# A change to a kernel

A Trainium2 kernel in raw Bass. Each change is traced through the code before it is run; then its result is given, and at the end why.

## The inputs

From the reference program:

~~~python
kernel_name = 'mk_cond_resid_d2_seqx_r8_1b612b'
_drawn_inputs = setup_inputs
def setup_inputs(seed: int=0):
    np.random.seed(seed)
    _w = jnp.asarray
    def _rec_inputs():
        import jax
        import jax.numpy as jnp
        _rk = jax.random.key(seed)
        x = -0.000125 + 0.9999 * jax.random.normal(jax.random.fold_in(_rk, 1), (64, 32, 512), jnp.float32)
        _lenS = 32 - jax.random.randint(jax.random.fold_in(_rk, 7), (64,), 0, max(1, 32 // 4) + 1, jnp.int32)
        _lenS2 = 32 - jax.random.randint(jax.random.fold_in(_rk, 8), (64,), 0, max(1, 32 // 4) + 1, jnp.int32)
        condB_codebook = -0.0625 + 0.715345 * jax.random.normal(jax.random.fold_in(_rk, 11), (64,), jnp.float32)
        itok_B_0_15 = jax.random.randint(jax.random.fold_in(_rk, 12), (64,), 0, 16, jnp.int32)
        return (x, condB_codebook, itok_B_0_15)
    x, condB_codebook, itok_B_0_15 = _rec_inputs()
    def _L0_cond_setup():
        import jax, jax.numpy as jnp
        import numpy as np
        GROUP = 128
        LORA_ALPHA = 32.0
        LORA_RANK = 64
        key = jax.random.key(seed)
        k1, k2, k3, k4 = jax.random.split(key, 4)
        O, I = (512, 512)
        x = jax.random.normal(k1, (4, 256, I), dtype=jnp.float32)
        weight = jax.random.normal(k2, (O, I), dtype=jnp.float32) * 0.02
        wg = weight.reshape(O, I // GROUP, GROUP)
        scale_log = jnp.log(jnp.clip(jnp.max(jnp.abs(wg), axis=2, keepdims=True), 1e-05))
        codebook = jnp.array([-1.0, -0.25, 0.0, 1.0], dtype=jnp.float32)
        lora_A = jax.random.normal(k3, (LORA_RANK, I), dtype=jnp.float32) * 0.02
        lora_B = jax.random.normal(k4, (O, LORA_RANK), dtype=jnp.float32) * 0.02
        return {'x': x, 'weight': weight, 'scale_log': scale_log, 'codebook': codebook, 'lora_A': lora_A, 'lora_B': lora_B}
    _L0_cond_all = _L0_cond_setup()
    _L0_cond_in = {k: v for k, v in _L0_cond_all.items() if k in ('weight', 'scale_log', 'lora_A', 'lora_B')}
    del _L0_cond_all
    def _L1_cond_setup():
        import jax, jax.numpy as jnp
        import numpy as np
        B, C, T = (64, 32, 512)
        S, D = (16, 32)
        key = jax.random.key(seed)
        k1, k2, k3 = jax.random.split(key, 3)
        x = jax.random.normal(k1, (B, C, T), dtype=jnp.float32)
        condition = jax.random.randint(k2, (B,), 0, S, dtype=jnp.int64)
        bound = float(np.sqrt(6.0 / C))
        weights = jax.random.uniform(k3, (S, C, D), dtype=jnp.float32, minval=-bound, maxval=bound)
        return {'x': x, 'condition': condition, 'weights': weights}
    _L1_cond_all = _L1_cond_setup()
    _L1_cond_in = {k: v for k, v in _L1_cond_all.items() if k in ('weights',)}
    del _L1_cond_all
    return {'x': x, 'condB_codebook': condB_codebook, 'itok_B_0_15': itok_B_0_15, 'L0_cond_weight': _L0_cond_in['weight'], 'L0_cond_scale_log': _L0_cond_in['scale_log'], 'L0_cond_lora_A': _L0_cond_in['lora_A'], 'L0_cond_lora_B': _L0_cond_in['lora_B'], 'L1_cond_weights': _L1_cond_in['weights']}
def setup_inputs(seed=0):
    import zlib
    import numpy as np
    out = dict(_drawn_inputs(seed))
    spreads = {}
    factors = {}
    for name, (base, spread) in spreads.items():
        noise = np.random.default_rng([zlib.crc32(name.encode()), seed]).standard_normal(out[name].shape)
        drawn = base * np.exp(spread * noise) if base else spread * noise
        out[name] = jnp.asarray(drawn.astype(out[name].dtype))
    for name, factor in factors.items():
        out[name] = (out[name] * factor).astype(out[name].dtype)
    return out
~~~

## The kernel

This version passes the check below. Parts that the changes do not touch are left out, as marked.

~~~python
from contextlib import ExitStack
import concourse.bass as bass
from concourse import mybir
ALU = mybir.AluOpType
ACT = mybir.ActivationFunctionType
F32 = mybir.dt.float32
F32R = mybir.dt.float32r
I32 = mybir.dt.int32
AX_X = mybir.AxisListType.X
P = 128
BIG = 1.5e38
SLOTS = 8
# ... lines 13 to 16 left out
ROUND = 1.5 * 2.0 ** 23 + 127.0
EXP_COEFFS = [1 / 5040.0, 1 / 720.0, 1 / 120.0, 1 / 24.0, 1 / 6.0, 0.5, 1.0]
B, C, T, O, R, L, NE = 64, 32, 512, 512, 64, 64, 16
PB = P // C
RT = B * C // P
OC = O // P
G = T // P
PAIRS = RT // 2
HD = C // 2
KINDS = 2 * NE
# ... lines 27 to 43 stand in the diff
        def sb(name, shape, dt=F32):
            return ctx.enter_context(nc.sbuf_tensor(name, shape, dt))
        def sem(name):
            return ctx.enter_context(nc.semaphore(name))
        x_sb = sb("x_sb", [P, RT, T])
        w_sb = sb("w_sb", [P, OC, T])
        lora_sb = sb("lora_sb", [R, T + O])
        levels_sb = sb("levels_sb", [P, OC * G + L])
        la_sb = lora_sb[:, 0:T]
        lbt_sb = lora_sb[:, T:T + O]
        slog = levels_sb[:, 0:OC * G]
        cb_raw = levels_sb[:, OC * G:OC * G + L]
        tok_sb = sb("tok_sb", [KINDS, P], I32)
        kind_no = sb("kind_no", [KINDS, P], I32)
        chosen = sb("chosen", [KINDS + 2, P])
        halves = sb("halves", [KINDS + 2, HD * C])
        turned_pick = sb("turned_pick", [P, HD, 2, RT])
# ... lines 61 to 66 stand in the diff
        tree = sb("tree", [P, L + 1])
        used = sb("used", [P, L])
        unused = sb("unused", [P, L])
        level = sb("level", [P, L])
        held = sb("held", [P, L + 1])
        step = sb("step", [P, L])
        slot_step = sb("slot_step", [P, L])
        step_up = sb("step_up", [P, L])
        key = sb("key", [P, L])
        match = sb("match", [P, SLOTS + 1, L])
        top = sb("top", [P, SLOTS])
        top_step = sb("top_step", [P, SLOTS])
        base = sb("base", [P, 1])
# ... lines 80 to 86 stand in the diff
        e_t = sb("e_t", [P, NSC])
        e_k = sb("e_k", [P, NSC])
        e_r = sb("e_r", [P, NSC])
        e_2k = sb("e_2k", [P, NSC])
        e_p = sb("e_p", [P, 2, NSC])
        scale = sb("scale", [P, OC, G])
        rscale = sb("rscale", [P, OC, G])
        delta = sb("delta", [P, OC, T])
# ... lines 95 to 101 stand in the diff
        search = sb("search", [P, 2, T])
        m_hi = sb("m_hi", [P, OC, T], F32R)
        m_lo = sb("m_lo", [P, OC, T], F32R)
        z_hi = sb("z_hi", [P, G, RT * P], F32R)
        z_lo = sb("z_lo", [P, G, RT * P], F32R)
        out_sb = x_sb
        ps = ctx.enter_context(nc.psum_tensor("ps", [P, N_BANKS, T], F32))
        lora_in = sem("lora_in")
        levels_in = sem("levels_in")
        warm_ready = sem("warm_ready")
        tok_in = sem("tok_in")
        w_in = [sem(f"w_in{u}") for u in range(OC)]
        x_in = [sem(f"x_in{i}") for i in range(PAIRS)]
        experts_in = sem("experts_in")
        last_rows_clear = sem("last_rows_clear")
        kinds_numbered = sem("kinds_numbered")
        diagonal_ready = sem("diagonal_ready")
# ... lines 119 to 125 stand in the diff
        ident_ready = sem("ident_ready")
        blocks_clear = sem("blocks_clear")
        minus_ready = sem("minus_ready")
        lora_ready = sem("lora_ready")
        delta_ready = sem("delta_ready")
        levels_counted = sem("levels_counted")
        scaled = sem("scaled")
        wg_ready = [sem(f"wg_ready{u}") for u in range(OC)]
        normed = [sem(f"normed{u}") for u in range(OC)]
        fixed_made = sem("fixed_made")
        identity_added = sem("identity_added")
        fixed_ready = sem("fixed_ready")
        eff_ready = sem("eff_ready")
        turned = sem("turned")
# ... lines 140 to 148 stand in the diff
        last_copied = sem("last_copied")
        stored = sem("stored")
        dve_step = sem("dve_step")
        search_step = sem("search_step")
        level_read = sem("level_read")
        HN = T // 2
        def z_banks(p):
            first = FIRST_Z_BANK + 2 * (p % Z_SLOTS)
            return slice(first, first + 2)
        def z_bank(r):
# ... lines 159 to 164 stand in the diff
            return blocks[q * C:(q + 1) * C, first:first + HALF_RT, q * C:(q + 1) * C
                          ].rearrange("p r (h d) -> p r h d", h=2)
        def turned_block(q, first):
            return turned_pick[q * C:(q + 1) * C, :, :, first:first + HALF_RT].rearrange("p d h r -> p r h d")
        turn_bank = ps[:, TURN_BANK].rearrange("p (g o) -> p g o", g=G)
        block = ctx.enter_context(nc.Block())
        @block.sync
        def _(sp):
            sp.dma_start(halves[0:KINDS], experts).then_inc(experts_in, 16)
            sp.dma_start(lora_sb[:], lora).then_inc(lora_in, 16)
            def load_x(i):
                sp.dma_start(x_sb[:, 2 * i:2 * i + 2], x_rows[:, 2 * i:2 * i + 2]).then_inc(x_in[i], 16)
            def load_w(u):
                sp.dma_start(w_sb[:, u], weight[u * P:(u + 1) * P]).then_inc(w_in[u], 16)
# ... lines 179 to 190 left out
            for n in range(N_OUT - 1):
                u, b = n // NB, n % NB
                sp.wait_ge(out_copied, n + 1)
                sp.dma_start(out[u * P:(u + 1) * P, b * T:(b + 1) * T], out_sb[:, n]).then_inc(stored, 16)
            for half in range(2):
                sp.wait_ge(last_copied, half + 1)
                at = (NB - 1) * T + half * HN
                sp.dma_start(out[(OC - 1) * P:OC * P, at:at + HN],
                             out_sb[:, N_OUT - 1, half * HN:(half + 1) * HN]).then_inc(stored, 16)
            sp.wait_ge(stored, 16 * (N_OUT + 1))
        @block.gpsimd
        def _(pool):
            nc.gpsimd.memset(ident[:], 0.0).then_inc(pool_step, 1)
            pool.wait_ge(pool_step, 1)
            nc.gpsimd.affine_select(out=ident[:], in_=ident[:], compare_op=ALU.not_equal, fill=1.0, base=0,
                                    pattern=[[-1, P]], channel_multiplier=1).then_inc(ident_ready, 1)
            nc.gpsimd.iota(kind_no[:].rearrange("k (q h r) -> k q h r", q=PB, h=2),
                           pattern=[[0, PB], [-NE, 2], [0, RT]], base=0, channel_multiplier=1
                           ).then_inc(kinds_numbered, 1)
            pool.wait_ge(ident_ready, 1)
            pool.wait_ge(kinds_numbered, 1)
            pool.wait_ge(last_rows_clear, 2)
            nc.gpsimd.affine_select(out=chosen[KINDS:].rearrange("k (q h r) -> k q h r", q=PB, h=2),
                                    in_=chosen[KINDS:].rearrange("k (q h r) -> k q h r", q=PB, h=2),
                                    compare_op=ALU.not_equal, fill=1.0, base=0,
                                    pattern=[[0, PB], [-1, 2], [0, RT]], channel_multiplier=1
                                    ).then_inc(diagonal_ready, 1)
            nc.gpsimd.affine_select(out=halves[KINDS:].rearrange("k (d c) -> k d c", c=C),
                                    in_=halves[KINDS:].rearrange("k (d c) -> k d c", c=C),
# ... lines 220 to 225 stand in the diff
                searched[0] += 1 + 4 * L + 2 * G
                pool.wait_ge(normed[u], 1)
                nc.gpsimd.memset(search[:, 1], 0.0).then_inc(search_step, 1)
                pool.wait_ge(search_step, first + 1)
                with pool.Fori(0, L) as k:
                    nc.gpsimd.tensor_copy(one_level[:, 0:1], tree[:, bass.ds(k, 1)]).then_inc(search_step, 1)
                    nc.gpsimd.tensor_copy(one_level[:, 1:2], step[:, bass.ds(k, 1)]).then_inc(search_step, 1)
                    pool.wait_ge(search_step, k * 4 + (first + 3))
                    pool.sem_inc(level_read, 1)
                    nc.gpsimd.tensor_scalar(search[:, 0], norm[:, u], one_level[:, 0:1], one_level[:, 1:2],
                                            ALU.is_gt, ALU.mult).then_inc(search_step, 1)
                    pool.wait_ge(search_step, k * 4 + (first + 4))
                    nc.gpsimd.tensor_tensor(search[:, 1], search[:, 1], search[:, 0], ALU.add
                                            ).then_inc(search_step, 1)
                    pool.wait_ge(search_step, k * 4 + (first + 5))
                    pool.sem_inc(level_read, 1)
                for g in range(G):
                    group = slice(g * P, (g + 1) * P)
                    nc.gpsimd.tensor_scalar(search[:, 0, group], search[:, 1, group], scale[:, u, g:g + 1], None,
                                            ALU.mult).then_inc(search_step, 1)
                pool.wait_ge(search_step, first + 1 + 4 * L + G)
                for g in range(G):
                    group = slice(g * P, (g + 1) * P)
# ... lines 249 to 269 stand in the diff
            act.dma_start(tok_sb[:], tokens.rearrange("(o n) -> o n", o=1).broadcast_to([KINDS, P])
                          ).then_inc(tok_in, 16)
            act.dma_start(levels_sb[:], levels).then_inc(levels_in, 16)
            act.wait_ge(ident_ready, 1)
            nc.scalar.activation(warm_sb[:], ident[:, 0:1], ACT.Copy).then_inc(warm, 1)
            nc.scalar.activation(minus_ident[:], ident[:], ACT.Copy, scale=-1.0).then_inc(minus_ready, 1)
# ... lines 276 to 312 stand in the diff
                                     ).then_inc(m_hi_ready, 1)
# ... lines 314 to 345 stand in the diff
                nc.tensor.matmul(ps[:, LORA_BANKS[u]], lbt_sb[:, u * P:(u + 1) * P], la_sb, start=True, stop=True
                                 ).then_inc(lora_ready, 1)
            def make_z(p):
# ... lines 349 to 373 stand in the diff
                else:
                    pe.wait_ge(m_lo_ready, u)
                for g in range(G):
# ... lines 377 to 434 stand in the diff
            def run(ins):
                done[0] += 1
                ins.then_inc(dve_step, 1)
                return done[0]
# ... lines 439 to 445 stand in the diff
            dve.wait_ge(kinds_numbered, 1)
            dve.wait_ge(tok_in, 16)
            V.tensor_tensor(chosen[0:KINDS], tok_sb[:], kind_no[:], ALU.is_equal).then_inc(chosen_ready, 1)
            dve.wait_ge(levels_in, 16)
            a = run(V.tensor_scalar(e_x[:], slog, -87.0, 88.0, ALU.max, ALU.min))
            b = run(V.tensor_reduce(cbmax[:, 0:1], cb_raw, AX_X, ALU.max, apply_absolute_value=True))
            need(a)
            a = run(V.tensor_scalar(e_t[:], e_x[:], LOG2E, ROUND, ALU.mult, ALU.add))
            need(b)
            b = run(V.tensor_scalar(cbmax[:, 1:2], cbmax[:, 0:1], 1e-8, None, ALU.max))
            need(a)
            a = run(V.tensor_scalar(e_k[:], e_t[:], ROUND, None, ALU.subtract))
            need(b)
            b = run(V.reciprocal(cbmax[:, 0:1], cbmax[:, 1:2]))
            need(a)
            a = run(V.scalar_tensor_tensor(e_r[:], e_k[:], -LN2_HI, e_x[:], ALU.mult, ALU.add))
            need(b)
            b = run(V.tensor_scalar(half_cb[:], cb_raw, cbmax[:, 0:1], 0.5, ALU.mult, ALU.mult))
            need(a)
            a = run(V.scalar_tensor_tensor(e_r[:], e_k[:], -LN2_LO, e_r[:], ALU.mult, ALU.add))
            run(V.memset(tree[:, 0:1], -BIG))
            run(V.memset(tree[:, L:L + 1], BIG))
            run(V.memset(held[:, 0:1], 0.0))
            need(b)
            b = run(V.tensor_tensor(tree[:, 1:L], half_cb[:, 0:L - 1], half_cb[:, 1:L], ALU.add))
            run(V.tensor_scalar(cb[:], cb_raw, cbmax[:, 0:1], None, ALU.mult))
            run(V.tensor_scalar(e_2k[:].bitcast(I32), e_t[:].bitcast(I32), 23, None, ALU.logical_shift_left))
            need(a)
            a = run(V.tensor_scalar(e_p[:, 0], e_r[:], EXP_COEFFS[0], None, ALU.mult))
            n_exp = 1
            s = L // 4
            while s >= 1:
                nodes, low, high = tree[:, s:L:2 * s], tree[:, 0:L:2 * s], tree[:, 2 * s:L + 1:2 * s]
                need(b)
                b = run(V.tensor_tensor(nodes, nodes, low, ALU.max))
                need(a)
                a = run(V.scalar_tensor_tensor(e_p[:, n_exp % 2], e_p[:, (n_exp - 1) % 2], EXP_COEFFS[n_exp],
                                               e_r[:], ALU.add, ALU.mult))
                n_exp += 1
                need(b)
                b = run(V.tensor_tensor(nodes, nodes, high, ALU.min))
                if s == L // 4:
# ... lines 488 to 497 stand in the diff
            need(a)
            a = run(V.scalar_tensor_tensor(e_p[:, n_exp % 2], e_p[:, (n_exp - 1) % 2], EXP_COEFFS[n_exp],
                                           e_r[:], ALU.add, ALU.mult))
            need(b)
            k1 = run(V.tensor_scalar(key[:], used[:], 2 * BIG, -BIG, ALU.mult, ALU.add))
            b = run(V.tensor_scalar(unused[:], used[:], -1.0, 1.0, ALU.mult, ALU.add))
            b2 = run(V.tensor_tensor(level[:], used[:], cb[:], ALU.mult))
            need(k1)
            k1 = run(V.tensor_tensor(key[:], key[:], tree[:, 0:L], ALU.min))
            c = run(V.tensor_reduce(count[:], used[:], AX_X, ALU.add))
            need(b2)
            b = run(V.tensor_tensor_scan(held[:, 1:L + 1], unused[:], level[:], 0.0, ALU.mult, ALU.add))
            need(k1)
# ... lines 511 to 516 stand in the diff
            a = run(V.scalar_tensor_tensor(scale_flat, e_p[:, n_exp % 2], 1.0, e_2k[:], ALU.add, ALU.mult))
            need(max(b, c))
            b = run(V.tensor_scalar(slot_step[:], step[:], few[:, 0:1], None, ALU.mult))
            need(a)
            V.reciprocal(rscale[:].rearrange("p u g -> p (u g)"), scale_flat).then_inc(scaled, 1)
            need(b)
            b = run(V.scalar_tensor_tensor(step_up[:], tree[:, 0:L], -BIG, slot_step[:], ALU.is_gt, ALU.mult))
            run(V.scalar_tensor_tensor(match[:, SLOTS], tree[:, 0:L], -BIG, slot_step[:], ALU.is_equal, ALU.mult,
# ... lines 525 to 536 stand in the diff
                dve.wait_ge(w_in[u], 16)
                dve.wait_ge(delta_ready, u + 1)
                V.tensor_tensor(wg[:, u], w_sb[:, u], delta[:, u], ALU.add).then_inc(wg_ready[u], 1)
            def normalize(u):
                dve.wait_ge(wg_ready[u], 1)
                dve.wait_ge(scaled, 1)
                V.tensor_tensor(norm[:, u].rearrange("p (g i) -> p g i", g=G),
# ... lines 544 to 573 stand in the diff
                need(a)
                for g in range(G):
# ... lines 576 to 592 stand in the diff
    from concourse.bass_utils import run_bass_kernel_spmd
    tokens = np.asarray(inputs["itok_B_0_15"]).reshape(RT, PB).T
    experts = np.asarray(inputs["L1_cond_weights"]).transpose(0, 2, 1).reshape(NE, 2, HD, C)
    scale_log = np.asarray(inputs["L0_cond_scale_log"]).reshape(OC, P, G).transpose(1, 0, 2).reshape(P, OC * G)
    codebook = np.broadcast_to(np.asarray(inputs["condB_codebook"]), (P, L))
    laid = {
        "x": np.asarray(inputs["x"]).reshape(B * C, T),
        "tokens": np.repeat(tokens[:, None], 2, axis=1).reshape(P),
        "weight": inputs["L0_cond_weight"],
        "levels": np.concatenate([scale_log, codebook], axis=1),
        "lora": np.concatenate([inputs["L0_cond_lora_A"], np.asarray(inputs["L0_cond_lora_B"]).T], axis=1),
# ... lines 604 to 614 left out
    return np.asarray(r.results[0]["out_0"]).T.reshape(B, C, O)
~~~

## The check

Each version is built for the chip and then run in the instruction-level simulator with its race detector on. The run must end, and the outputs must be finite and agree with the reference within bounds. A version can fail by a data race, a semaphore race, a deadlock, NaN or inf, wrong values, a read of memory that it has not written, or a refusal by the build. The simulator fills memory that was never written with NaN and refuses most reads of bytes that still belong to an earlier tile.

## Change 1, to the kernel above

~~~diff
--- before.py
+++ after.py
@@ -27,17 +27,20 @@
 NB = 4
 N_OUT = OC * NB
 WARM_UP = 6
-KEEP_WARM = 3
 HALF_RT = RT // 2
 TURN0_AFTER = 6
+CHAINS = 2
+LINKS = SLOTS // CHAINS
 N_BANKS = 8
 TURN_BANK = 0
 LORA_BANKS = (0, 1, 6, 7)
 PICK_BANK = 7
 Z_SLOTS = 3
 FIRST_Z_BANK = 2
-OUT_BANKS = (1, 2, 3, 4)
-LAST_BANKS = (6, 7)
+OUT_BANKS = (1, 6, 7, 2, 3, 4, 5)
+POOL_ROUNDS = (1, 2)
+POOL_LOW = (0, 1, 2, 3, 4, 5)
+PE_LOW = (6, 7)
 def build(nc, x, tokens, weight, levels, lora, experts, out):
     x_rows = x.rearrange("(r p) t -> p r t", p=P)
     with ExitStack() as ctx:
@@ -61,6 +64,7 @@
         blocks = sb("blocks", [P, RT, P])
         ident = sb("ident", [P, P])
         minus_ident = sb("minus_ident", [P, P], F32R)
+        one_w = sb("one_w", [P, P])
         cb = sb("cb", [P, L])
         half_cb = sb("half_cb", [P, L])
         cbmax = sb("cbmax", [P, 2])
@@ -80,7 +84,6 @@
         count = sb("count", [P, 1])
         few = sb("few", [P, 1])
         count_i = sb("count_i", [P, 1], I32)
-        warm_w = sb("warm_w", [P, P])
         warm_sb = sb("warm_sb", [P, 1])
         NSC = OC * G
         e_x = sb("e_x", [P, NSC])
@@ -95,7 +98,8 @@
         wg = sb("wg", [P, OC, T])
         norm = sb("norm", [P, OC, T])
         fixed = sb("fixed", [P, OC, T])
-        jump = sb("jump", [P, 3, T])
+        kept = sb("kept", [P, CHAINS, T])
+        raised = sb("raised", [P, CHAINS, T])
         acc = sb("acc", [P, T])
         eff = sb("eff", [P, 2, T])
         one_level = sb("one_level", [P, 2])
@@ -119,7 +123,8 @@
         chosen_ready = sem("chosen_ready")
         pick_ready = sem("pick_ready")
         pick_turned = sem("pick_turned")
-        blocks_ready = sem("blocks_ready")
+        act_blocks_ready = sem("act_blocks_ready")
+        pool_blocks_ready = sem("pool_blocks_ready")
         late_blocks_clear = sem("late_blocks_clear")
         late_blocks_ready = sem("late_blocks_ready")
         pool_step = sem("pool_step")
@@ -140,9 +145,13 @@
         m_hi_ready = sem("m_hi_ready")
         m_lo_ready = sem("m_lo_ready")
         z_ready = sem("z_ready")
-        z_hi_ready = sem("z_hi_ready")
-        z_less_hi = sem("z_less_hi")
-        z_lo_ready = sem("z_lo_ready")
+        z_kept = [sem(f"z_kept{p}") for p in range(PAIRS)]
+        z_hi_ready = [sem(f"z_hi_ready{p}") for p in range(PAIRS)]
+        z_less_hi = [sem(f"z_less_hi{p}") for p in range(PAIRS)]
+        z_lo_ready = [sem(f"z_lo_ready{p}") for p in range(PAIRS)]
+        slots_found = sem("slots_found")
+        link_cut = sem("link_cut")
+        link_raised = sem("link_raised")
         warm = sem("warm")
         out_ready = sem("out_ready")
         out_copied = sem("out_copied")
@@ -159,6 +168,10 @@
             return ps[:, FIRST_Z_BANK + 2 * (r // 2 % Z_SLOTS) + r % 2].rearrange("p (g n) -> p g n", g=G)
         def pair(zz, p):
             return zz[:, :, 2 * p * P:2 * (p + 1) * P].rearrange("t g (s n) -> t s g n", s=2)
+        def z_rows(p):
+            return x_sb[:, 2 * p:2 * p + 2]
+        def z_kept_rows(p):
+            return z_rows(p).rearrange("t s (g n) -> t s g n", g=G)
         def out_bank(n):
             return ps[:, OUT_BANKS[n % len(OUT_BANKS)]]
         def own_block(q, first):
@@ -220,6 +233,13 @@
                                     compare_op=ALU.not_equal, fill=1.0, base=0,
                                     pattern=[[1, HD], [-1, C]], channel_multiplier=HD).then_inc(diagonal_ready, 1)
             pool.wait_ge(diagonal_ready, 2)
+            pool.wait_ge(blocks_clear, 1)
+            pool.wait_ge(pick_turned, 1)
+            for q in (0, 1):
+                nc.gpsimd.tensor_copy(own_block(q, 0), turned_block(q, 0)).then_inc(pool_blocks_ready, 1)
+            pool.wait_ge(late_blocks_clear, 1)
+            for q in range(PB):
+                nc.gpsimd.tensor_copy(own_block(q, HALF_RT), turned_block(q, HALF_RT)).then_inc(late_blocks_ready, 1)
             searched = [0]
             def search_all(u):
                 first = searched[0]
@@ -249,21 +269,32 @@
                     nc.gpsimd.tensor_tensor(fixed[:, u, group], fixed[:, u, group], search[:, 0, group], ALU.add
                                             ).then_inc(search_step, 1)
                 pool.wait_ge(search_step, searched[0])
-            def complete(u):
-                pool.wait_ge(fixed_made, u + 1)
-                own = fixed[:, u, u * P:(u + 1) * P]
-                nc.gpsimd.tensor_tensor(own, own, ident[:], ALU.add).then_inc(identity_added, 1)
-                pool.wait_ge(identity_added, u + 1)
+            def round_z(p):
+                pool.wait_ge(z_kept[p], 1)
+                nc.gpsimd.tensor_copy(pair(z_hi, p), z_kept_rows(p)).then_inc(z_hi_ready[p], 1)
+            def low_z(p):
+                pool.wait_ge(z_kept[p], 1)
+                pool.wait_ge(z_hi_ready[p], 1)
+                nc.gpsimd.tensor_tensor(pair(z_lo, p), z_kept_rows(p), pair(z_hi, p).bitcast(F32), ALU.subtract
+                                        ).then_inc(z_lo_ready[p], 1)
+            pool.wait_ge(late_blocks_ready, PB)
             pool.wait_ge(levels_counted, 1)
             used_levels = pool.value_load(count_i[0:1, 0:1], min_val=1, max_val=L)
             with pool.If(used_levels > SLOTS + 1):
-                for u in range(OC):
-                    complete(u)
-                    search_all(u)
-                    pool.sem_inc(fixed_ready, 1)
+                pool.wait_ge(fixed_made, 1)
+                search_all(0)
+                pool.sem_inc(fixed_ready, 1)
             with pool.If(used_levels <= SLOTS + 1):
                 for u in range(OC):
-                    complete(u)
+                    pool.sem_inc(fixed_ready, 1)
+            for p in POOL_LOW:
+                if p in POOL_ROUNDS:
+                    round_z(p)
+                low_z(p)
+            with pool.If(used_levels > SLOTS + 1):
+                for u in range(1, OC):
+                    pool.wait_ge(fixed_made, u + 1)
+                    search_all(u)
                     pool.sem_inc(fixed_ready, 1)
         @block.scalar
         def _(act):
@@ -276,37 +307,38 @@
             nc.scalar.activation(blocks[:, HALF_RT:], ident[:].rearrange("p (o n) -> p o n", o=1
                                                                          ).broadcast_to([P, HALF_RT, P]),
                                  ACT.Copy, scale=0.0).then_inc(late_blocks_clear, 1)
-            def place_blocks(first):
-                for q in (2, 3):
-                    nc.scalar.activation(own_block(q, first), turned_block(q, first), ACT.Copy
-                                         ).then_inc(blocks_ready if first == 0 else late_blocks_ready, 1)
             def keep_delta(u):
                 act.wait_ge(lora_ready, u + 1)
                 nc.scalar.activation(delta[:, u], ps[:, LORA_BANKS[u]], ACT.Copy, scale=LORA_SCALE
                                      ).then_inc(delta_ready, 1)
             act.wait_ge(blocks_clear, 1)
-            act.wait_ge(late_blocks_clear, 1)
             act.wait_ge(pick_turned, 1)
-            place_blocks(0)
-            keep_delta(0)
-            place_blocks(HALF_RT)
-            for u in range(1, OC):
+            for q in (2, 3):
+                nc.scalar.activation(own_block(q, 0), turned_block(q, 0), ACT.Copy).then_inc(act_blocks_ready, 1)
+            for u in range(OC):
                 keep_delta(u)
-            def high_z(p):
+            def z_rows_in_psum(p):
+                return ps[:, z_banks(p)].rearrange("t s (g n) -> t s g n", g=G)
+            def keep_z(p):
                 act.wait_ge(z_ready, p + 1)
-                nc.scalar.activation(pair(z_hi, p), ps[:, z_banks(p)].rearrange("t s (g n) -> t s g n", g=G), ACT.Copy
-                                     ).then_inc(z_hi_ready, 1)
+                nc.scalar.activation(z_rows(p), ps[:, z_banks(p)], ACT.Copy).then_inc(z_kept[p], 1)
+            def round_z(p):
+                act.wait_ge(z_ready, p + 1)
+                nc.scalar.activation(pair(z_hi, p), z_rows_in_psum(p), ACT.Copy).then_inc(z_hi_ready[p], 1)
+            def round_kept_z(p):
+                act.wait_ge(z_kept[p], 1)
+                nc.scalar.activation(pair(z_hi, p), z_kept_rows(p), ACT.Copy).then_inc(z_hi_ready[p], 1)
             def low_z(p):
-                act.wait_ge(z_less_hi, p + 1)
-                nc.scalar.activation(pair(z_lo, p), ps[:, z_banks(p)].rearrange("t s (g n) -> t s g n", g=G), ACT.Copy
-                                     ).then_inc(z_lo_ready, 1)
-            def normalize(u):
-                act.wait_ge(scaled, 1)
-                act.wait_ge(wg_ready[u], 1)
-                for g in range(G):
-                    group = slice(g * P, (g + 1) * P)
-                    last = nc.scalar.activation(norm[:, u, group], wg[:, u, group], ACT.Copy, scale=rscale[:, u, g:g + 1])
-                last.then_inc(normed[u], 1)
+                act.wait_ge(z_less_hi[p], 1)
+                nc.scalar.activation(pair(z_lo, p), z_rows_in_psum(p), ACT.Copy).then_inc(z_lo_ready[p], 1)
+            links = [0]
+            def raise_links(i):
+                for chain in range(CHAINS):
+                    s = chain * LINKS + i
+                    links[0] += 1
+                    act.wait_ge(link_cut, links[0])
+                    nc.scalar.activation(raised[:, chain], kept[:, chain], ACT.Identity, bias=top_step[:, s:s + 1]
+                                         ).then_inc(link_raised, 1)
             def high_m(u):
                 act.wait_ge(turned, u + 1)
                 nc.scalar.activation(m_hi[:, u].rearrange("p (g o) -> p g o", g=G), turn_bank, ACT.Copy
@@ -314,32 +346,53 @@
             def copy_out(n):
                 act.wait_ge(out_ready, n + 1)
                 nc.scalar.activation(out_sb[:, n], out_bank(n), ACT.Copy).then_inc(out_copied, 1)
-            for p in range(PAIRS):
-                high_z(p)
-                if p > 0:
-                    low_z(p - 1)
-                if p == TURN0_AFTER:
-                    high_m(0)
-            low_z(PAIRS - 1)
-            for n in range(N_OUT - 1):
-                if n % NB == NB - 1:
-                    high_m(n // NB + 1)
-                copy_out(n)
-                if n == 0:
-                    normalize(2)
-                if n == NB:
-                    normalize(3)
+            keep_z(0)
+            round_z(0)
+            keep_z(1)
+            act.wait_ge(slots_found, SLOTS)
+            raise_links(1)
+            keep_z(2)
+            raise_links(2)
+            keep_z(3)
+            raise_links(3)
+            keep_z(4)
+            keep_z(5)
+            high_m(0)
+            round_z(6)
+            round_kept_z(3)
+            raise_links(1)
+            round_kept_z(4)
+            round_z(7)
+            raise_links(2)
+            round_kept_z(5)
+            low_z(6)
+            raise_links(3)
+            low_z(7)
+            copy_out(0)
+            copy_out(1)
+            high_m(1)
+            copy_out(2)
+            copy_out(3)
+            for u in range(1, OC - 1):
+                raise_links(1)
+                raise_links(2)
+                copy_out(u * NB)
+                raise_links(3)
+                copy_out(u * NB + 1)
+                copy_out(u * NB + 2)
+                high_m(u + 1)
+                copy_out(u * NB + 3)
+            for b in range(NB - 1):
+                copy_out((OC - 1) * NB + b)
             for half in range(2):
                 act.wait_ge(out_ready, N_OUT + half)
-                nc.scalar.activation(out_sb[:, N_OUT - 1, half * HN:(half + 1) * HN], ps[:, LAST_BANKS[half], 0:HN],
+                nc.scalar.activation(out_sb[:, N_OUT - 1, half * HN:(half + 1) * HN], out_bank(N_OUT - 1 + half)[:, 0:HN],
                                      ACT.Copy).then_inc(last_copied, 1)
         @block.tensor
         def _(pe):
-            def keep_warm(n):
-                for _ in range(n):
-                    nc.tensor.matmul(ps[:, FIRST_Z_BANK, 0:P], warm_w[:], warm_w[:], start=True, stop=True)
             pe.wait_ge(warm_ready, 1)
-            keep_warm(WARM_UP)
+            for _ in range(WARM_UP):
+                nc.tensor.matmul(ps[:, FIRST_Z_BANK, 0:P], one_w[:], one_w[:], start=True, stop=True)
             def lora(u):
                 if LORA_BANKS[u] == PICK_BANK:
                     pe.wait_ge(pick_turned, 1)
@@ -349,25 +402,28 @@
                 pe.wait_ge(x_in[p], 16)
                 if p == 0:
                     pe.wait_ge(blocks_clear, 1)
-                    pe.wait_ge(blocks_ready, PB)
+                    pe.wait_ge(act_blocks_ready, 2)
+                    pe.wait_ge(pool_blocks_ready, 2)
                 if p == PAIRS // 2:
                     pe.wait_ge(late_blocks_clear, 1)
                     pe.wait_ge(late_blocks_ready, PB)
                 if p == Z_SLOTS - 1:
                     pe.wait_ge(delta_ready, OC)
                 if p >= Z_SLOTS:
-                    pe.wait_ge(z_lo_ready, p - Z_SLOTS + 1)
+                    pe.wait_ge(z_kept[p - Z_SLOTS], 1)
+                    if p == Z_SLOTS:
+                        pe.wait_ge(z_hi_ready[0], 1)
                 for r in (2 * p, 2 * p + 1):
                     for g in range(G):
                         last = nc.tensor.matmul(z_bank(r)[:, g], x_sb[:, r, g * P:(g + 1) * P], blocks[:, r],
                                                 start=(g == 0), stop=False, skip_group_check=True)
                 last.then_inc(z_ready, 1)
             def less_high(p):
-                pe.wait_ge(z_hi_ready, p + 1)
+                pe.wait_ge(z_hi_ready[p], 1)
                 for r in (2 * p, 2 * p + 1):
                     last = nc.tensor.matmul(z_bank(r), minus_ident[:], z_hi[:, :, r * P:(r + 1) * P],
                                             start=False, stop=True, skip_group_check=True)
-                last.then_inc(z_less_hi, 1)
+                last.then_inc(z_less_hi[p], 1)
             def turn(u):
                 if u == 0:
                     pe.wait_ge(delta_ready, 1)
@@ -377,58 +433,78 @@
                     pe.wait_ge(eff_ready, u * G + g + 1)
                     last = nc.tensor.transpose(turn_bank[:, g, :], eff[:, u % 2, g * P:(g + 1) * P], ident[:])
                 last.then_inc(turned, 1)
-            def accumulate(dst, u, n_cols, next_u=None):
-                k = 0
-                for mm, zz in ((m_hi, z_lo), (m_hi, z_hi), (m_lo, z_hi)):
-                    if mm is m_lo:
-                        pe.wait_ge(m_lo_ready, u + 1)
-                        if next_u is not None:
-                            turn(next_u)
-                    for g in range(G):
-                        last = nc.tensor.matmul(dst, mm[:, u, g * P:(g + 1) * P], zz[:, g, n_cols],
-                                                start=(k == 0), stop=(k == 3 * G - 1))
-                        k += 1
-                last.then_inc(out_ready, 1)
-            def product(n):
-                u, b = n // NB, n % NB
-                pe.wait_ge(m_hi_ready, u + 1)
+            def add_pass(dst, mm, zz, u, n_cols, first=False, last=False):
+                for g in range(G):
+                    made = nc.tensor.matmul(dst, mm[:, u, g * P:(g + 1) * P], zz[:, g, n_cols],
+                                            start=first and g == 0, stop=last and g == G - 1)
+                if last:
+                    made.then_inc(out_ready, 1)
+            def columns(n):
+                return slice(n % NB * T, (n % NB + 1) * T)
+            def high_passes(n):
                 if n == 0:
                     pe.wait_ge(delta_ready, OC)
-                    pe.wait_ge(z_lo_ready, 2)
-                if n == 1:
-                    pe.wait_ge(z_lo_ready, PAIRS - 1)
-                if n == NB - 1:
-                    pe.wait_ge(z_lo_ready, PAIRS)
+                    pe.wait_ge(m_hi_ready, 1)
+                if n == 3:
+                    pe.wait_ge(z_lo_ready[6], 1)
+                for p in (2 * n, 2 * n + 1):
+                    pe.wait_ge(z_hi_ready[p], 1)
+                add_pass(out_bank(n), m_hi, z_hi, 0, columns(n), first=True)
+                pe.wait_ge(m_lo_ready, 1)
+                add_pass(out_bank(n), m_lo, z_hi, 0, columns(n))
+            def low_pass(n):
+                for p in (2 * n, 2 * n + 1):
+                    pe.wait_ge(z_lo_ready[p], 1)
+                add_pass(out_bank(n), m_hi, z_lo, 0, columns(n), last=True)
+            def product(n):
+                u = n // NB
+                pe.wait_ge(m_hi_ready, u + 1)
+                if n == NB + 1:
+                    pe.wait_ge(z_lo_ready[7], 1)
                 if n >= len(OUT_BANKS):
                     pe.wait_ge(out_copied, n - len(OUT_BANKS) + 1)
-                turns = b == NB - 1 and u + 1 < OC
-                accumulate(out_bank(n), u, slice(b * T, (b + 1) * T), u + 1 if turns else None)
+                add_pass(out_bank(n), m_hi, z_lo, u, columns(n), first=True)
+                add_pass(out_bank(n), m_hi, z_hi, u, columns(n))
+                pe.wait_ge(m_lo_ready, u + 1)
+                if n % NB == NB - 1 and u + 1 < OC:
+                    turn(u + 1)
+                add_pass(out_bank(n), m_lo, z_hi, u, columns(n), last=True)
+            def last_half(half):
+                u, first = OC - 1, (NB - 1) * T + half * HN
+                cols = slice(first, first + HN)
+                dst = out_bank(N_OUT - 1 + half)[:, 0:HN]
+                pe.wait_ge(out_copied, N_OUT - len(OUT_BANKS) + half)
+                add_pass(dst, m_hi, z_lo, u, cols, first=True)
+                add_pass(dst, m_hi, z_hi, u, cols)
+                add_pass(dst, m_lo, z_hi, u, cols, last=True)
             pe.wait_ge(diagonal_ready, 2)
             pe.wait_ge(experts_in, 16)
             pe.wait_ge(chosen_ready, 1)
             nc.tensor.matmul(ps[:, PICK_BANK], chosen[:], halves[:], start=True, stop=True).then_inc(pick_ready, 1)
-            keep_warm(KEEP_WARM)
             pe.wait_ge(lora_in, 16)
-            lora(0)
-            lora(1)
+            for u in range(OC):
+                lora(u)
             pe.wait_ge(ident_ready, 1)
             pe.wait_ge(minus_ready, 1)
             for p in range(PAIRS):
                 make_z(p)
-                if p == 0:
-                    lora(2)
-                    lora(3)
-                else:
-                    less_high(p - 1)
                 if p == TURN0_AFTER:
                     turn(0)
-            for n in range(N_OUT - 1):
+            high_passes(0)
+            less_high(6)
+            high_passes(1)
+            less_high(7)
+            low_pass(0)
+            low_pass(1)
+            high_passes(2)
+            high_passes(3)
+            turn(1)
+            low_pass(2)
+            low_pass(3)
+            for n in range(NB, N_OUT - 1):
                 product(n)
-                if n == 0:
-                    less_high(PAIRS - 1)
             for half in range(2):
-                at = (NB - 1) * T + half * HN
-                accumulate(ps[:, LAST_BANKS[half], 0:HN], OC - 1, slice(at, at + HN))
+                last_half(half)
         @block.vector
         def _(dve):
             done = [0]
@@ -439,7 +515,7 @@
             def need(n):
                 dve.wait_ge(dve_step, n)
             V = nc.vector
-            V.memset(warm_w[:], 0.0).then_inc(warm_ready, 1)
+            V.memset(one_w[:], 1.0).then_inc(warm_ready, 1)
             V.memset(chosen[KINDS:], 0.0).then_inc(last_rows_clear, 1)
             V.memset(halves[KINDS:], 0.0).then_inc(last_rows_clear, 1)
             V.memset(blocks[:, 0:HALF_RT], 0.0).then_inc(blocks_clear, 1)
@@ -488,10 +564,6 @@
                     dve.wait_ge(pick_ready, 1)
                     V.transpose(turned_pick[:].rearrange("p d h r -> p (d h r)"), ps[:, PICK_BANK]
                                 ).then_inc(pick_turned, 1)
-                    dve.wait_ge(blocks_clear, 1)
-                    dve.wait_ge(pick_turned, 1)
-                    for q in (0, 1):
-                        V.tensor_copy(own_block(q, 0), turned_block(q, 0)).then_inc(blocks_ready, 1)
                 s //= 2
             need(b)
             b = run(V.tensor_tensor(used[:], tree[:, 0:L], tree[:, 1:L + 1], ALU.is_lt))
@@ -511,6 +583,7 @@
             k1 = run(V.max(top[:], key[:]))
             need(c)
             c = run(V.tensor_scalar(few[:], count[:], float(SLOTS + 1), None, ALU.is_le))
+            V.tensor_copy(count_i[:], count[:]).then_inc(levels_counted, 1)
             need(b)
             b = run(V.tensor_tensor(step[:], held[:, 1:L + 1], held[:, 0:L], ALU.subtract))
             scale_flat = scale[:].rearrange("p u g -> p (u g)")
@@ -525,12 +598,8 @@
                                        accum_out=base[:]))
             need(max(b, k1))
             for s in range(SLOTS):
-                slots_known = run(V.scalar_tensor_tensor(match[:, s], key[:], top[:, s:s + 1], step_up[:],
-                                                         ALU.is_equal, ALU.mult, accum_out=top_step[:, s:s + 1]))
-            V.tensor_copy(count_i[:], count[:]).then_inc(levels_counted, 1)
-            dve.wait_ge(late_blocks_clear, 1)
-            for q in (0, 1):
-                V.tensor_copy(own_block(q, HALF_RT), turned_block(q, HALF_RT)).then_inc(late_blocks_ready, 1)
+                V.scalar_tensor_tensor(match[:, s], key[:], top[:, s:s + 1], step_up[:], ALU.is_equal, ALU.mult,
+                                       accum_out=top_step[:, s:s + 1]).then_inc(slots_found, 1)
             def of_groups(scales):
                 return scales.rearrange("p (g o) -> p g o", o=1).broadcast_to([P, G, P])
             def add_lora(u):
@@ -544,30 +613,44 @@
                                 wg[:, u].rearrange("p (g i) -> p g i", g=G), of_groups(rscale[:, u]), ALU.mult
                                 ).then_inc(normed[u], 1)
             def make_fixed(u):
-                V.scalar_tensor_tensor(fixed[:, u], delta[:, u], 2.0, w_sb[:, u], ALU.mult, ALU.add
-                                       ).then_inc(fixed_made, 1)
+                run(V.scalar_tensor_tensor(fixed[:, u], delta[:, u], 2.0, w_sb[:, u], ALU.mult, ALU.add))
+                return done[0]
+            def add_identity(u, made):
+                own = fixed[:, u, u * P:(u + 1) * P]
+                need(made)
+                V.tensor_tensor(own, own, ident[:], ALU.add).then_inc(fixed_made, 1)
             def low_m(u):
                 dve.wait_ge(m_hi_ready, u + 1)
                 V.tensor_tensor(m_lo[:, u].rearrange("p (g o) -> p g o", g=G), turn_bank,
                                 m_hi[:, u].bitcast(F32).rearrange("p (g o) -> p g o", g=G),
                                 ALU.subtract).then_inc(m_lo_ready, 1)
-            def quantize(u, between):
+            links = [0]
+            def cut_first(u, chain):
+                s = chain * LINKS
+                V.tensor_scalar(kept[:, chain], norm[:, u], top[:, s:s + 1], top_step[:, s:s + 1], ALU.is_gt, ALU.mult
+                                ).then_inc(link_cut, 1)
+            def cut_link(u, chain, i):
+                s = chain * LINKS + i
+                links[0] += 1
+                dve.wait_ge(link_raised, links[0])
+                made = V.scalar_tensor_tensor(kept[:, chain], norm[:, u], top[:, s:s + 1], raised[:, chain],
+                                              ALU.is_gt, ALU.mult)
+                if i < LINKS - 1:
+                    made.then_inc(link_cut, 1)
+                    return None
+                return run(made)
+            def start_chains(u):
                 dve.wait_ge(normed[u], 1)
-                def step_over(s):
-                    return run(V.tensor_scalar(jump[:, s % 3], norm[:, u], top[:, s:s + 1], top_step[:, s:s + 1],
-                                               ALU.is_gt, ALU.mult))
-                j = step_over(0)
-                ahead = step_over(1)
-                need(j)
-                a = run(V.scalar_tensor_tensor(acc[:], jump[:, 0], base[:, 0:1], norm[:, u], ALU.add, ALU.subtract))
-                for s in range(1, SLOTS):
-                    now = max(ahead, a)
-                    if s + 1 < SLOTS:
-                        ahead = step_over(s + 1)
-                    if s in between:
-                        between[s]()
-                    need(now)
-                    a = run(V.tensor_tensor(acc[:], acc[:], jump[:, s % 3], ALU.add))
+                for chain in range(CHAINS):
+                    cut_first(u, chain)
+            def cut_links(u, i):
+                return [cut_link(u, chain, i) for chain in range(CHAINS)]
+            def finish(u, cuts):
+                need(cuts[0])
+                a = run(V.scalar_tensor_tensor(acc[:], kept[:, 0], base[:, 0:1], norm[:, u], ALU.add, ALU.subtract))
+                need(max(a, cuts[1]))
+                a = run(V.tensor_tensor(acc[:], acc[:], kept[:, 1], ALU.add))
+                dve.wait_ge(fixed_made, u + 1)
                 dve.wait_ge(fixed_ready, u + 1)
                 if u >= 2:
                     dve.wait_ge(turned, u - 1)
@@ -576,17 +659,36 @@
                     group = slice(g * P, (g + 1) * P)
                     V.scalar_tensor_tensor(eff[:, u % 2, group], acc[:, group], scale[:, u, g:g + 1],
                                            fixed[:, u, group], ALU.mult, ALU.add).then_inc(eff_ready, 1)
+            dve.wait_ge(ident_ready, 1)
             add_lora(0)
             normalize(0)
-            need(slots_known)
-            quantize(0, {1: lambda: make_fixed(0)})
+            dve.wait_ge(slots_found, SLOTS)
+            start_chains(0)
+            made = make_fixed(0)
+            cut_links(0, 1)
+            add_identity(0, made)
+            cut_links(0, 2)
+            finish(0, cut_links(0, 3))
             add_lora(1)
             normalize(1)
-            make_fixed(1)
-            quantize(1, {1: lambda: low_m(0), 3: lambda: add_lora(2), 4: lambda: make_fixed(2)})
-            quantize(2, {2: lambda: low_m(1), 3: lambda: add_lora(3), 4: lambda: make_fixed(3)})
-            quantize(3, {2: lambda: low_m(2)})
-            low_m(3)
+            start_chains(1)
+            low_m(0)
+            made = make_fixed(1)
+            cut_links(1, 1)
+            add_identity(1, made)
+            cut_links(1, 2)
+            finish(1, cut_links(1, 3))
+            for u in range(2, OC):
+                add_lora(u)
+                normalize(u)
+                made = make_fixed(u)
+                start_chains(u)
+                add_identity(u, made)
+                cut_links(u, 1)
+                low_m(u - 1)
+                cut_links(u, 2)
+                finish(u, cut_links(u, 3))
+            low_m(OC - 1)
 def kernel(**inputs):
     import numpy as np
     import concourse.bacc as bacc
~~~

### Trace

1. Hunks in order.
 - Constants: `OUT_BANKS` becomes seven banks (1,6,7,2,3,4,5); `CHAINS=2`, `LINKS=4`; `POOL_LOW`, `POOL_ROUNDS`.
 - Buffers: `one_w` replaces `warm_w`; `kept` and `raised` (2×T each) replace `jump` (3×T).
 - Semaphores: `blocks_ready` splits into two; z semaphores become per-pair lists; `slots_found`, `link_cut`, `link_raised` are new.
 - Pool: copies blocks, rounds z pairs 1 and 2, makes low z 0..5, searches tile 0 before and tiles 1..3 after.
 - ScalarE: keeps z in `x_sb`, raises links.
 - PE: new pass order. VectorE: two chains, identity add.

2. Space. Added per partition: `kept` and `raised` 8 KiB, minus `jump` 6 KiB: +2 KiB. `one_w` equals `warm_w`. Visible large buffers: x_sb 32 tiles? RT = 64*32/128 = 16, T=512, so 32 KiB; w 8, lora 4, blocks 8, delta/wg/norm/fixed 8 each, search 4, m 16, z 2×32 KiB, halves 2 KiB. The sum is near 175 KiB, under the roughly 208 KiB the Trainium skill states. No refusal here.

3. Semaphore count. PAIRS=8, so three new lists plus one replacing three scalars: 32 in place of 3. The visible total stays near 100, below the 256 on the core, of which some are reserved.

4. Block placement on Pool. Quote `pool.wait_ge(pick_turned, 1)` then `tensor_copy(own_block(q,0), ...)` for q 0,1; ScalarE does q 2,3. PE waits `act_blocks_ready` 2 and `pool_blocks_ready` 2: matches. The late half is 4 copies by Pool after `late_blocks_clear`, PE waits `late_blocks_ready` PB=4. `late_blocks_clear` comes from ScalarE activation before its own waits, so it arrives. Operands are SBUF: legal.

5. Does the early ScalarE order deadlock? PE: pick, then lora(0..3). Lora banks 0,1,6,7; bank 7 waits `pick_turned`. VectorE issues the transpose at s == L//4 after `pick_ready`, independent of later things. ScalarE keep_delta 0..3 needs lora only. It closes.

6. z slots. Banks for pair p: 2+2*(p%3): pairs 0,3,6 in 2,3; 1,4,7 in 4,5; 2,5 in 6,7. Pair 2 waits `delta_ready` 4. Pair 3 waits `z_kept[0]` and `z_hi_ready[0]`: both PSUM readers of pair 0. Pairs 4 to 7 wait z_kept[1..4]. Pairs 1..5 are rounded from SBUF `z_kept_rows`, so only keep_z reads their banks. Pairs 6,7 are read by ScalarE round_z and low_z after less_high. Warm-up matmuls in bank 2 are PE order.

7. keep_z writes `z_rows(p)` = x_sb[:,2p:2p+2], which make_z(p) reads. `z_ready` p+1 is incremented by the last matmul, and matmuls complete in order. Closed. out_sb = x_sb too: copy_out(n) writes x_sb[:, n], tile n lies in pair n//2. Last readers of kept rows: Pool low_z(p), p=0..5, rows 0..11, each after the rounding of its pair (`z_hi_ready[p]`). copy_out(0) waits out_ready 1, after low_pass(0), which waits z_lo_ready[0],[1]; so rows 0..3 are released. copy_out(1): low_pass(1) waits 2,3; row 1 fine. copy_out(4..11) writes rows 4..11: pairs 2..5. out_ready 3 (low_pass(2)) waits z_lo 4,5. Rows 12..15 have no kept rows, but make_z reads of x rows 12..15 precede. For the race detector, Pool's z_lo_ready to PE to out_ready to ScalarE is transitive. Closed.

8. z_hi semaphores. round_z(0) ScalarE; 1,2 Pool; 3,4,5 ScalarE round_kept; 6,7 ScalarE. high_passes(1) needs pairs 2,3; high_passes(2) needs 4,5; high_passes(3) 6,7. Pool low_z(p) waits z_hi_ready[p] for 3..5 from ScalarE. F32R written by Pool `tensor_copy` from F32, read as bitcast F32; low written in F32R by Pool tensor_tensor. The rounding mode is an arithmetic matter, and z_lo takes whatever remains.

9. PE banks in products. n=0..6 use 1,6,7,2,3,4,5. high_passes(0): bank 1; lora(1) used it; waits `delta_ready` 4. Bank 6 (n=1) and bank 7 (n=2): pair 5 was there, reader keep_z(5). high_passes(1) waits z_hi_ready[2],[3]. Is keep_z(5) ordered? high_passes(0) waits `m_hi_ready` 1: ScalarE high_m(0) is issued after keep_z(5), and the Trainium skill states that queue is strict FIFO; its wait also names nothing of keep_z(5). Does completion follow? Pool copies of z_hi[5] by round_kept_z wait z_kept[5], later. Same-engine activations write in order; m_hi_ready at completion of a later ScalarE instruction in a FIFO implies the earlier read's end. The passing code likewise leaned on m_lo/z semaphores per engine; here, besides, high_passes(0) comes before n=1. Bank 2 (n=3): pair 6, reader low_z(6); waits z_lo_ready[6]. Bank 3 (n=4): pair 6 too. Bank 4 (n=5): waits z_lo_ready[7]. Bank 5 (n=6) follows.

10. n ≥ 7 waits out_copied n-6: n=7 needs tile 0 copied, value 1. Right. Last halves: N_OUT-1=15, 16: banks 15%7=1 → 6, 16%7=2 → 7. Previous users: 15 → 8, 16 → 9. Wait is out_copied 16-7+half = 9, 10: tiles 8, 9 copied. Right.

11. less_high(6),(7) between high_passes: z_hi_ready[6] from ScalarE round_z(6), after high_m(0). The accumulation of bank 1 with `first=True` then less_high in banks 2,3 are different banks. Bank 1's low pass later continues with start False; nothing else starts in bank 1. Banks 6, 7, 2 likewise; turn(1) uses bank 0. Closed.

12. turn(1) waits eff_ready 5..8 and m_lo(0) read of bank 0. high_passes(0) waited m_lo_ready 1. low_m(0) on VectorE is issued after finish(0) and start_chains(1), no PE wait beyond. For u≥2, turn comes after m_lo_ready u.

13. Link order. VectorE: cut_first ×2 gives link_cut 1,2. ScalarE raise_links(1): waits link_cut 1, 2. Are increments from one queue ordered? Same engine. raised[chain] incs link_raised 1,2; cut_link waits 1,2, writes kept, link_cut 3,4; raise 2: 3,4; raise 3: 5,6; i=3 cut no link_cut. Per tile 6 and 6. Next tile cut_first: link_cut 7,8; ScalarE waits 7, 8. WAR kept: cut_first(u+1) overwrites kept, which finish(u) read on the same VectorE, and finish(u) awaits both reads by `need` before start_chains(u+1); raise_links(3) reads of kept were finished via link_raised. kept[chain] in cut_link vs ScalarE read: link_raised. raised rewritten by ScalarE waits link_cut of the cut that read it, except i=1 of the next tile: link_cut 7, posted by a later VectorE instruction than the cut that read raised (i=3, posted dve_step, awaited in finish by `need` before start_chains(u+1)). For u≥2, same.

14. Chain values: kept = (norm>top[s])·raised, raised = kept + top_step[s]. This sums steps if thresholds within a chain rise with crossing implied: chain requires that exceeding the latter threshold implies the former. `V.max(top, key)` gives descending order. Then top[0] is the largest: x > top[1] but not top[0] gives kept0 = 0, raised = step1, kept = step1; correct. x ≤ top[1] implies x ≤ top[0], so zero is right. Descending is the required order. Unused slots: key = -BIG with step_up 0 there? step_up masks out position 0, where tree is -BIG, and at the other unused positions held does not change, so zero steps; norm > -BIG adds 0. Fine.

15. Deadlock across ScalarE: raise_links(1) sits after keep_z(1) and needs cut_first(0): VectorE needs w_in[0], delta_ready, slots_found; none needs z. Later raise_links for tile 1, between round_kept_z(3) and (4): needs VectorE start_chains(1), after finish(0), which waits `fixed_ready` 1 from Pool. Pool's fixed_ready loop precedes z rounds; if the search branch is taken, `search_all(0)` needs normed, fixed_made 1: VectorE add_identity(0), before finish. low_m(0) waits m_hi_ready 1: high_m(0) earlier on ScalarE, needing turn(0), after make_z(6), needing late blocks, z_kept[3]. Fine. raise_links(3) for tile 1 before low_z(7); less_high(7) after high_passes(1), which needs Pool round 2 and z_hi 3. Tile 1's finish is not needed before copy_out(0). For tile 2, raise_links(1) after copy_out(3): VectorE low_m(1) needs high_m(1), earlier. turn(2) in product(7) needs eff of tile 2, needing raise_links(3), before copy_out(5); raise_links precede copy_out(4), (5). product(7) needs out_copied 1. OK. high_m(2) after copy_out(6), turn(2) inside product 7. Fine.

16. fixed_ready in the many-level branch: finish(1) waits 2, Pool delivers after low_z(5), needing round_kept_z(5), which sits after raise_links(2) of tile 1; those need only cuts. Fine. `sem_inc` in the low branch reaches 4; VectorE's fixed_made wait stands beside it.

17. finish reads norm, base: `base` accum is issued via run before `need(max(b,k1))`; that value need not cover it. finish(0)'s need(cuts[0]) is a later dve_step count, covering it. `scale` is read by VectorE: `normalize` waits `scaled`, after need(a). level_read, search loops are unchanged; searched grows per call. top_step for ScalarE: `slots_found` 8. top itself read on VectorE after slots. count_i: `V.tensor_copy(count_i[:], count[:])` after need(c), where c is the reduce: covered. ident on VectorE: waits ident_ready.

18. Pool norm versus VectorE normalize: Pool waits normed[u]. Pool reading `search` temp is its own. x kept rows read by Pool wait z_kept. In search_all, `tree`/`step`/`scale` reads follow normed, which follows `scaled`; step's order comes through dve_step. No fault found; the riskiest new access is bank reuse at n=1, 2 after keep_z(5), closed by `m_hi_ready` and FIFO, with z_kept rows under copy_out closed by z_lo_ready. The forecast is a pass, with residual doubt over ordering and values.

Verdict before the run: it passes the check (chance of passing: 71 in 100).

### Result

The version passed the check.

## Why change 1 passed

A near version failed with a data race:

~~~text
RaceCondition: Serialization hazard (Pool instruction with Q7 core 0 reading SBUF partitions 32-47 then Pool instruction with Q7 core 2 reading SBUF partitions 32-47): the earlier instruction is Pool instruction #14 and engine Pool is only synchronized with Pool instructions through #12 when the current instruction issues; two Q7 cores both reading, or both writing, the same 16 SBUF partitions at the same time can corrupt data and hang the Pool engine (seen on trn2 hardware). Make the Pool engine wait for the earlier instruction's completion before it issues the current one.
Earlier instruction:
[cut]
~~~

From that version to this one:

~~~diff
--- before.py
+++ after.py
@@ -278,4 +278,5 @@
                 nc.gpsimd.tensor_tensor(pair(z_lo, p), z_kept_rows(p), pair(z_hi, p).bitcast(F32), ALU.subtract
                                         ).then_inc(z_lo_ready[p], 1)
+            pool.wait_ge(late_blocks_ready, PB)
             pool.wait_ge(levels_counted, 1)
             used_levels = pool.value_load(count_i[0:1, 0:1], min_val=1, max_val=L)
~~~

The riskiest place is Pool's own queue. The change adds block copies whose operands start at partition 32*q: `nc.gpsimd.tensor_copy(own_block(q, HALF_RT), turned_block(q, HALF_RT))`. With cores counted from the operand's start partition, the q = 1 copy has core 0 read partitions 32-47. A later Pool instruction over all 128 partitions has core 2 read the same ones. Among themselves the copies are safe: for each q, core 0 takes the first 16 partitions and core 1 the next 16.

The line that keeps the rest apart is `pool.wait_ge(late_blocks_ready, PB)`, placed after the copies. All four late copies must complete before Pool issues full-width work.

The near version lacks exactly that line. PE waits on `late_blocks_ready`, but Pool does not, and its message names core 0 then core 2 on partitions 32-47. Instruction #14 is likely a q = 1 copy, and the later one likely the first full-width Pool read after the copies; the message is cut, so neither is certain. The message states the hazard on trn2, and it bears the core rule out by naming core 0 on partitions 32-47; the Trainium skill adds that consecutive Pool instructions are no barrier between the cores.

The trace in hindsight. The pass was reached without the deciding line. Step 4 counted the block copies' semaphores for PE, and step 18 named PSUM bank reuse as riskiest; no step asked which Q7 cores touch partitions 32-47 or quoted Pool's wait on `late_blocks_ready`.

Step 2, "near 175 KiB", is false: with `acc`, `eff`, `kept`, `raised`, `turned_pick`, `match` and the small ones counted, the printed buffers come to about 195 KiB, still under 208.

Step 3, "three new lists plus one replacing three scalars", is false: `z_kept` is the one new list and three lists replace scalars; 32 in place of 3 holds.

Step 4, "before its own waits", is false: `act.wait_ge(ident_ready, 1)` precedes the activation that posts `late_blocks_clear`. The conclusion that it arrives holds, since Pool posts `ident_ready` early.

Step 9, "Pool copies of z_hi[5] by round_kept_z", is false: `round_kept_z(5)` is a ScalarE activation, as step 8 says.

Step 14, "chain requires that exceeding the latter threshold implies the former", is false: exceeding the former must imply exceeding the latter, which is what the descending order accepted later in that step gives.

The run settles the doubt over ordering and values in the simulator only.

To carry over. When a change puts Pool instructions with different start partitions on one queue, map each Q7 core to its 16 partitions from the operand's start, and check that Pool itself waits for the earlier one wherever two cores meet on the same partitions; a wait on another engine need not serve.
